# A change to a kernel

A Trainium2 kernel in raw Bass. Each change is traced through the code before it is run; then its result is given, and at the end why.

## The inputs

The reference program's inputs, by name, type and shape:

~~~text
dense_ctx: float32 [2048, 16]
ids: int32 [2048, 8]
tbl_0: float32 [1250, 1024]
tbl_1: float32 [1000, 1024]
tbl_2: float32 [1250, 1024]
tbl_3: float32 [12500, 1024]
tbl_4: float32 [1000, 1024]
tbl_5: float32 [1250, 1024]
tbl_6: float32 [12500, 1024]
tbl_7: float32 [1250, 1024]
W_top1: float32 [1040, 512]
b_top1: float32 [512]
W_top2: float32 [512, 256]
b_top2: float32 [256]
W_top3: float32 [256, 1]
L0_rec_Wn1: float32 [1024, 1024]
L0_rec_bn1: float32 [1024]
L0_rec_Wn2: float32 [1024, 1024]
L0_rec_bn2: float32 [1024]
L0_rec_Wa1: float32 [2048, 1024]
L0_rec_ba1: float32 [1024]
L0_rec_Wa2: float32 [1024, 1024]
L0_rec_ba2: float32 [1024]
L0_rec_Wo1: float32 [2048, 1024]
L0_rec_bo1: float32 [1024]
L0_rec_Wo2: float32 [1024, 1024]
L0_rec_bo2: float32 [1024]
L0_rec_not_idx: int32 [2]
L0_rec_and_pairs: int32 [2, 2]
L0_rec_or_pairs: int32 [1, 2]
~~~

## The kernel

This version passes the check below. Parts that the changes do not touch are left out, as marked.

~~~python
from contextlib import ExitStack
import numpy as np
import concourse.bass as bass
from concourse import mybir
B, F, H = 2048, 8, 1024
D, M1, M2 = 16, 512, 256
TABLE_ROWS = [1250, 1000, 1250, 12500, 1000, 1250, 12500, 1250]
TABLE_START = [sum(TABLE_ROWS[:f]) for f in range(F)]
ALL_ROWS = sum(TABLE_ROWS)
NOTS, AND_PAIRS, OR_PAIRS = 2, 2, 1
P = 128
KT = H // P
MT1, MT2 = M1 // P, M2 // P
BLOCK = 512
BLOCKS = B // BLOCK
RT = BLOCK // P
TILES = B // P
HALF = H // 2
SLOTS = 2 * (AND_PAIRS + OR_PAIRS)
C_NOT = 0
C_PX = C_NOT + NOTS
C_PT = C_PX + SLOTS
C_ALL = C_PT + SLOTS
COLS = C_ALL + F
# ... lines 25 to 32 left out
RING = 4
G_FOLD = 2 * KT
G_NOT = NOTS * 2 * KT
G_AND = AND_PAIRS * KT + MT1
G_OR = KT + 2 * MT1
G0_NOT = G_FOLD
G0_AND = G0_NOT + BLOCKS * G_NOT
G0_OR = G0_AND + BLOCKS * G_AND
# ... lines 41 to 47 stand in the diff
SEEN = F * RT
SPLIT_NOT = 1 + BLOCKS * NOTS * KT
SPLIT_AND = SPLIT_NOT + BLOCKS * AND_PAIRS * KT
PAIR_SLICES, SLICE = 2 * KT, 2 * H
IN_N2, IN_FA, IN_FO, IN_WT = KT, 2 * KT, 2 * KT + KT // 2, 3 * KT
X_BN1, X_BA1, X_BO1, X_N1, X_N2, X_FA, X_FO, X_WT, X_ROW, X_JOB, X_ALL = 0, 1, 2, 3, 4, 5, 6, 7, 8, 10, 12
U_N1, U_N2, U_FA, U_FO, U_WT, U_X, U_H, U_ALL, U_RA, U_RO, U_REM, U_JOB = 0, 1, 2, 3, 4, 5, 7, 9, 10, 11, 12, 13
# ... lines 55 to 58 left out
def build(nc, table, ids, fields, consts, smalls, bn2, wn1, wn2, pair_w, w2ta, w2to, wt1, wt1d,
# ... lines 60 to 64 left out
    with ctx:
        def sb(name, shape, dt=fp32):
            return ctx.enter_context(nc.sbuf_tensor(name, shape, dt))
        def sem(name):
            return ctx.enter_context(nc.semaphore(name))
        def dram(name, shape, dt=fp32):
            return nc.dram_tensor(name, shape, dt, kind="Internal").ap()
        t_rows = dram("t_rows", (NOTS * B, H))
        and_dram = dram("and_dram", (BLOCKS * P, MT1 * BLOCK))
        pair_split = dram("pair_split", (PAIR_SLICES, P, 2 * SLICE), fp16)
# ... lines 75 to 78 left out
        W = sb("W", [P, 16 * 2 * H], fp16)
# ... lines 80 to 83 left out
        rows = sb("rows", [P, 2, H])
# ... lines 85 to 93 left out
        idx = sb("idx", [P, TILES + RT, COLS], i32)
        stage = sb("stage", [P, 2, RT, COLS], i32)
        part_max = sb("part_max", [P, 16])
        all_max = sb("all_max", [P, 16])
# ... lines 98 to 109 left out
        W_not = W[:, :].rearrange("p (s h n) -> p s h n", s=16, h=2)
        W_pair = W[:, :].rearrange("p (s h n) -> p s h n", s=KT, h=2)
        Fs = Fw[:, :].rearrange("p (s h n) -> p s h n", s=KT // 2, h=2)
# ... lines 113 to 115 left out
        def as_rows(slot):
            return X[:, slot, :, :, :].rearrange("p h k n -> p (h k n)").bitcast(fp32)
# ... lines 118 to 123 stand in the diff
        Fos = X[:, 3, :, :, :].rearrange("p h k n -> p (h k n)").rearrange("p (s h n) -> p s h n", s=KT // 2, h=2)
        rem_area = as_rows(3).rearrange("p (s n) -> p s n", n=H)
        rem_sum, rem_t = rem_area[:, 0, :], [rem_area[:, 1 + j, :] for j in range(NOTS)]
        rem_acc = Wt[:, :].bitcast(fp32).rearrange("p (s n) -> p s n", n=H)
        wt2s = rem_area[:, 3, :].rearrange("p (k n) -> p k n", k=MT1)
        t_out = acc[:, :, :].rearrange("p m n -> p (m n)").rearrange("p (s n) -> p s n", n=H)
# ... lines 130 to 133 left out
        wt1ds, dens = side[0:D, 0, :], side[0:D, 1, :]
        mm = ctx.enter_context(nc.psum_tensor("mm", [P, RING, BLOCK], fp32))
        tp = ctx.enter_context(nc.psum_tensor("tp", [P, 2, BLOCK], fp32))
        tl = ctx.enter_context(nc.psum_tensor("tl", [P, 2, BLOCK], fp32))
# ... lines 138 to 140 left out
        fo_out, fo_in = sem("fo_out"), sem("fo_in")
        wn1_in, wn2_in = sem("wn1_in"), sem("wn2_in")
        slice_in = [sem(f"slice_in{m}") for m in range(KT)]
        job_read, job_stored = sem("job_read"), sem("job_stored")
        top_in, dense_in, and_in, and_out = sem("top_in"), sem("dense_in"), sem("and_in"), sem("and_out")
# ... lines 146 to 148 left out
        idx_ready, bvec_ready = sem("idx_ready"), sem("bvec_ready")
        staged, pool_holds = sem("staged"), sem("pool_holds")
        sp_holds = sem("sp_holds")
        max_asked, max_known = sem("max_asked"), sem("max_known")
        scaled = sem("scaled")
        slot_scaled = sem("slot_scaled")
        job_scaled = sem("job_scaled")
        copy_done, hi_done, lo_done = sem("copy_done"), sem("hi_done"), sem("lo_done")
        job_hi, job_lo = sem("job_hi"), sem("job_lo")
        not_in = [sem(f"not_in{s}") for s in range(RT)]
        seen_in = [sem(f"seen_in{s}") for s in range(2)]
# ... lines 160 to 165 stand in the diff
        rem_step, rem_summed = sem("rem_step"), sem("rem_summed")
        mm_full = sem("mm_full")
        act_freed = sem("act_freed")
# ... lines 169 to 172 left out
        turned = [sem("turned_a"), sem("turned_b")]
        high = [sem("high_a"), sem("high_b")]
        taken = [sem("taken_a"), sem("taken_b")]
        tl_full, tl_freed = sem("tl_full"), sem("tl_freed")
        h1_ready = sem("h1_ready")
        c1_ready, y_ready = sem("c1_ready"), sem("y_ready")
        acc_step = sem("acc_step")
        block = ctx.enter_context(nc.Block())
        @block.sync
        def _(sp):
# ... lines 183 to 188 left out
            for n in range(G_FOLD):
# ... lines 190 to 192 left out
                sp.dma_start(fold_w[:, n % RING, :, :].rearrange("p k m -> p (k m)"), w[n % KT]).then_inc(fold_in[n % RING], 16)
                if n == 1:
                    sp.dma_start(W[:, 0:KT * 2 * H].bitcast(fp32), wn1).then_inc(wn1_in, 16)
                if n == RING:
                    sp.dma_start(W[:, KT * 2 * H:2 * KT * 2 * H].bitcast(fp32), wn2).then_inc(wn2_in, 16)
                    sp.dma_start(bnb, bn2.partition_broadcast(P)).then_inc(bn2_in, 16)
                    for q, s in enumerate(t_stored + [and_out, y_out, job_stored] + rem_stored):
                        sp.dma_start(token[q:q + 1, :], consts[0:1, 0:P]).then_inc(s, 16)
            sp.wait_ge(lo_done, IN_FO + KT // 2)
            sp.dma_start(fo_split, X[:, 3, :, :, :].rearrange("p h k n -> p (h k n)")).then_inc(fo_out, 16)
# ... lines 203 to 221 stand in the diff
                                     t_out[:, bt % 2, :]).then_inc(t_stored[bt % 2], 16)
                    rem_store(i, 2 * j + 1)
            sp.wait_ge(job_stored, 16 * (1 + PAIR_SLICES))
            def pair_slice(m, q):
                sp.dma_start(W_pair[:, m, :, :].rearrange("p h n -> p (h n)"), pair_split[q]).then_inc(slice_in[m], 16)
# ... lines 227 to 269 left out
        def _(pool):
            def hold(what, value):
                pool.wait_ge(what, value)
                pool.sem_inc(pool_holds, 1)
            def gather(dst, source, bound, index):
                return pool.indirect_dma_start(dst, None, source, bass.IndirectOffsetOnAxis(ap=index, axis=0),
                                               bounds_check=bound, oob_is_err=False)
            def pair_row(tile, slot, buf, n, i=None, per=0):
                gather(rows[:, buf, :], table, ALL_ROWS - 1,
                       stage[:, tile // RT, tile % RT, C_PX + slot:C_PX + slot + 1]).then_inc(x_in[buf], 16)
                hold(x_in[buf], 16 * (n + 1) if i is None else i * per + 16 * (n + 1))
                gather(rows[:, buf, :], t_rows, NOTS * B - 1,
                       stage[:, tile // RT, tile % RT, C_PT + slot:C_PT + slot + 1]).then_inc(row_in[buf], 16)
            def over_partitions(c, n, asked, i=None, per=0):
                hold(max_asked, asked if i is None else i * per + asked)
                pool.partition_all_reduce(all_max[:, c:c + n], part_max[:, c:c + n], channels=P,
                                          reduce_op=MAX).then_inc(max_known, 1)
            hold(idx_ready, 1)
            for t in range(RT):
# ... lines 289 to 296 stand in the diff
                    hold(not_in[t], i * (16 * NOTS) + 16)
                hold(seen_done, i * SEEN + 1)
                pool.tensor_copy(stage[:, 0, :, :], idx[:, bass.ds(i * RT, RT), :]).then_inc(staged, 1)
                pool.tensor_copy(stage[:, 1, :, :], idx[:, bass.ds(i * RT + RT, RT), :]).then_inc(staged, 1)
                hold(staged, i * 2 + 2)
                for j in range(NOTS):
                    asked = 5 + 3 * j
                    for t in range(RT):
# ... lines 305 to 314 stand in the diff
                            hold(seen_done, i * SEEN + 1)
                        else:
# ... lines 317 to 361 stand in the diff
            pe.wait_ge(wt_in, 16)
            def turn(src, r, i=None, per=0):
                for h in range(2):
                    if i is not None or r:
                        pe.wait_ge(taken[h], r if i is None else i * per + r)
                    for k in range(KT // 2):
                        kk = h * (KT // 2) + k
                        last = pe.transpose(tp[:, h, k * P:(k + 1) * P], src[:, kk * P:(kk + 1) * P], ident)
                    last.then_inc(turned[h], 1)
            def products(bank, pairs):
                n = 0
                for a, b in pairs:
                    for pa, pb in ((0, 0), (0, 1), (1, 0)):
                        last = pe.matmul(bank, a(pa), b(pb), start=(n == 0), stop=(n == 3 * len(pairs) - 1))
                        n += 1
                return last
            for n in range(G_FOLD):
                pe.wait_ge(fold_in[n % RING], 16 * (n // RING + 1))
                if n >= RING:
                    pe.wait_ge(act_freed, n - RING + 1)
                for k in range(KT):
                    last = pe.matmul(mm[:, n % RING, :], fold_w[:, n % RING, k, :], T32[:, k, :],
                                     start=(k == 0), stop=(k == KT - 1))
                last.then_inc(mm_full, 1)
            pe.wait_ge(bvec_ready, 1)
            for m in range(MT1):
# ... lines 388 to 397 stand in the diff
                        pe.wait_ge(taken[h], i * R_NOT + (R0_NOT + j * RT))
                    if j == 0:
                        pe.wait_ge(lo_done, IN_N2)
                    for m in range(KT):
                        g = G0_NOT + j * 2 * KT + m
                        pe.wait_ge(act_freed, i * G_NOT + (g - RING + 1))
# ... lines 404 to 406 left out
                    if j == 0:
                        pe.wait_ge(lo_done, IN_N2 + KT)
                    for bt in range(RT):
# ... lines 410 to 413 left out
                        for nh in range(2):
                            g = G0_NOT + j * 2 * KT + KT + 2 * bt + nh
                            pe.wait_ge(act_freed, i * G_NOT + (g - RING + 1))
# ... lines 417 to 424 left out
            def top_group(bank, m, weights, x):
                return products(mm[:, bank, :],
# ... lines 427 to 434 stand in the diff
                        pe.wait_ge(taken[h], i * R_AND + (R0_AND + pair * 2 * RT))
                    for m in range(KT):
                        g = G0_AND + pair * KT + m
                        pe.wait_ge(slice_in[m], 16)
# ... lines 439 to 459 stand in the diff
                for m in range(KT):
                    pe.wait_ge(slice_in[m], 32)
                    if m < RING:
                        pe.wait_ge(dve_freed, i * (2 * MT1) + (MT1 + m + 1))
                    else:
                        pe.wait_ge(act_freed, i * KT + (G0_OR + m - RING + 1))
                    pair_group(m % RING, m, 0).then_inc(mm_full, 1)
                    if m % 2:
                        pe.wait_ge(rem_summed, i * RT + (m // 2 + 2))
                        turn(rem_sum, R0_OR + m // 2, i, R_OR)
                pe.wait_ge(h_split, i * KT + (SPLIT_AND + KT))
# ... lines 471 to 476 stand in the diff
                        if n < RING:
                            pe.wait_ge(act_freed, i * KT + (G0_OR + KT - RING + n + 1))
# ... lines 479 to 489 stand in the diff
                    pe.wait_ge(tl_freed, i * T_OR + (MT1 + m))
                    for k in range(MT1):
                        last = pe.matmul(tl[:, m % 2, :], wt2s[:, k, m * P:(m + 1) * P], acc[:, k, :],
                                         start=(k == 0), stop=(k == MT1 - 1))
                    last.then_inc(tl_full, 1)
                pe.wait_ge(tl_freed, i * T_OR + (MT1 + MT2 + 1))
                for k in range(MT2):
                    last = pe.matmul(tl[0:1, 0, :], small[:, S_W3 + k:S_W3 + k + 1], tmp[:, k, :],
                                     start=(k == 0), stop=(k == MT2 - 1))
                last.then_inc(tl_full, 1)
        @block.scalar
        def _(act):
            A = nc.scalar.activation
            def take(r, slot, t, scale, i=None, per=0):
                for h in range(2):
                    act.wait_ge(turned[h], (r if i is None else i * per + r) + 1)
                    A(X[:, slot, 0, h * KT // 2:(h + 1) * KT // 2, t * P:(t + 1) * P],
                      tp[:, h, :].rearrange("p (k b) -> p k b", k=KT // 2),
                      ACT.Copy, scale=up[:, scale:scale + 1]).then_inc(high[h], 1)
            def fold_out(n):
                act.wait_ge(mm_full, n + 1)
                dst = F32[:, n, :] if n < KT else Fo32[:, n - KT, :]
                A(dst, mm[:, n % RING, :], ACT.Copy).then_inc(act_freed, 1)
# ... lines 513 to 519 left out
            def slice_of(n):
# ... lines 521 to 523 left out
                src, c, base, ready = ((Fs, U_FA, IN_FA, 3) if n < IN_FO else
                                       (Fos, U_FO, IN_FO, 5) if n < IN_WT else (Ts, U_WT, IN_WT, 5))
                v = src[:, n - base, :, :]
                return v[:, 0, :], v.rearrange("p h n -> p (h n)").bitcast(fp32), c, ready
            def split(n):
                hi, whole, scale, ready = slice_of(n)
                split_in_place(n, hi, whole, scale, ready)
# ... lines 531 to 544 stand in the diff
            act.wait_ge(tl_full, 1)
            for n in range(IN_FO, IN_WT + KT // 2):
                split(n)
            act.wait_ge(fo_out, 16)
            def job(i, c):
                act.wait_ge(job_scaled, i * 4 + (c + 1))
                act.wait_ge(job_stored, i * 64 + 16 * (c + 1))
                A(job_out[:, 0, :], job_in_f, ACT.Copy,
                  scale=up[:, U_JOB + c % 2:U_JOB + c % 2 + 1]).then_inc(job_hi, 1)
            with act.Fori(0, BLOCKS) as i:
                for j in range(NOTS):
                    for m in range(KT):
# ... lines 557 to 559 left out
                        for dst in (Hb[:, 0, m, :], tmp[:, m % 2, :]):
# ... lines 561 to 568 stand in the diff
                        act.wait_ge(t_stored[bt % 2], i * (16 * NOTS * RT // 2) + 16 * (1 + j * RT // 2 + bt // 2))
                        for nh in range(2):
                            g = G0_NOT + j * 2 * KT + KT + 2 * bt + nh
# ... lines 572 to 582 stand in the diff
                        g = G0_AND + pair * KT + m
# ... lines 584 to 586 left out
                        for dst in dsts:
                            last = A(dst, mm[:, g % RING, :], ACT.Relu, bias=b_pair[:, 0, m:m + 1],
                                     scale=u_pair[:, m:m + 1])
                        last.then_inc(act_freed, 1)
                        n = pair * 2 * RT + m
                        take(R0_AND + n, 2 * (1 - pair) + m // RT, m % RT, U_ALL, i, R_AND)
                act.wait_ge(and_out, i * 16 + 16)
                for m in range(MT1):
                    g = G0_AND + AND_PAIRS * KT + m
# ... lines 596 to 603 stand in the diff
                    if m == 0:
                        act.wait_ge(y_ready, i + 1)
                    act.wait_ge(h_split, i * KT + (SPLIT_AND + m - 1))
                    for dst in (Hb[:, 0, m, :], tmp[:, m % 2, :]):
                        last = A(dst, mm[:, m % RING, :], ACT.Relu, bias=b_pair[:, 1, m:m + 1],
                                 scale=u_pair[:, KT + m:KT + m + 1])
                    last.then_inc(act_freed, 1)
                    if m % 2:
                        take(R0_OR + m // 2, 2, m // 2, U_REM, i, R_OR)
                for m in range(MT1):
                    for n in (2 * m, 2 * m + 1):
                        take(R0_OR + RT + n, n // RT, n % RT, U_ALL, i, R_OR)
                    act.wait_ge(acc_step, i * (3 * MT1) + (3 * m + 3))
                    A(acc[:, m, :], acc[:, m, :], ACT.Relu, bias=c1[:, m:m + 1]).then_inc(h1_ready, 1)
                for m in range(MT2):
                    act.wait_ge(tl_full, i * T_OR + (1 + MT1 + m + 1))
                    A(tmp[:, m, :], tl[:, m % 2, :], ACT.Relu,
                      bias=small[:, S_T2 + m:S_T2 + m + 1]).then_inc(tl_freed, 1)
                act.wait_ge(tl_full, i * T_OR + (1 + T_OR))
                A(acc[0:1, 0, :], tl[0:1, 0, :], ACT.Copy).then_inc(y_ready, 1)
                act.wait_ge(y_ready, i + 2)
                act.sem_inc(tl_freed, 1)
        @block.vector
        def _(dve):
            V = nc.vector
            steps = [0]
            def step(ins, i=None, per=0):
                steps[0] += 1
                ins.then_inc(dve_step, 1)
                dve.wait_ge(dve_step, steps[0] if i is None else i * per + steps[0])
# ... lines 634 to 642 left out
            at = [TILES * F + F]
# ... lines 644 to 711 left out
            step(V.tensor_scalar(valid, eq[:, 0, :], -1.0, 1.0, ALU.mult, ALU.add))
# ... lines 713 to 719 stand in the diff
                                   in1=bvec[:, :], op0=ALU.mult, op1=ALU.add).then_inc(bvec_ready, 1)
            asked = [0]
            def largest(dst, src):
                return V.tensor_reduce(dst, src, AX.X, ALU.max, apply_absolute_value=True)
            def col(t, c):
                return t[:, c:c + 1]
            def scale_from(c, value, i=None, per=0):
                step(V.tensor_scalar(col(down, c), value, LEAST, None, ALU.max), i, per)
                step(V.tensor_scalar(col(down, c).bitcast(i32), col(down, c).bitcast(i32), EXPONENT, None,
                                     ALU.bitwise_and), i, per)
                step(V.tensor_scalar(col(down, c), col(down, c), 2.0 ** -14, None, ALU.mult), i, per)
                step(V.reciprocal(col(up, c), col(down, c)), i, per)
            def sized(c, slices):
                for n, v in enumerate(slices):
                    largest(col(piece, n), v).then_inc(dve_step, 1)
                    steps[0] += 1
                dve.wait_ge(dve_step, steps[0])
                step(V.tensor_reduce(col(part_max, c), piece[:, 0:len(slices)], AX.X, ALU.max))
            def ask():
                asked[0] += 1
                dve.sem_inc(max_asked, 1)
            def f32_slices(v, n):
                return [v[:, s, :, :].rearrange("p h n -> p (h n)").bitcast(fp32) for s in n]
            def split_scale(n):
                return U_N1 if n < IN_N2 else U_N2 if n < IN_FA else U_FA if n < IN_FO else U_FO if n < IN_WT else U_WT
            def lo_in_place(n, v):
                dve.wait_ge(hi_done, n + 1)
                V.scalar_tensor_tensor(out=v[:, 1, :], in0=copied[n % 2], scalar=col(up, split_scale(n)), in1=v[:, 0, :],
                                       op0=ALU.mult, op1=ALU.subtract).then_inc(lo_done, 1)
# ... lines 749 to 751 left out
            sized(X_N1, f32_slices(W_not, range(KT)))
            ask()
            dve.wait_ge(max_known, 1)
# ... lines 755 to 778 stand in the diff
                step(V.scalar_tensor_tensor(out=bound, in0=col(all_max, X_ROW + j), scalar=col(u, V_BOUND),
                                            in1=col(all_max, X_BN1), op0=ALU.mult, op1=ALU.add), i, per)
                scale_from(U_H + j, bound, i, per)
                step(V.tensor_scalar(b_not[:, j, :], small[:, S_N1:S_N1 + KT], col(up, U_H + j), None, ALU.mult), i, per)
                step(V.scalar_tensor_tensor(out=col(u, V_NOT1 + j), in0=col(up, U_H + j), scalar=col(down, U_X + j),
                                            in1=col(down, U_N1), op0=ALU.mult, op1=ALU.mult), i, per)
                step(V.tensor_tensor(col(u, V_NOT2 + j), col(down, U_H + j), col(down, U_N2), ALU.mult), i, per)
                dve.sem_inc(slot_scaled, 1)
            for t in range(RT):
# ... lines 788 to 795 stand in the diff
                    dve.wait_ge(high[h], (r if i is None else i * per + r) + 1)
                    V.scalar_tensor_tensor(out=X[:, slot, 1, half, t * P:(t + 1) * P],
                                           in0=tp[:, h, :].rearrange("p (k b) -> p k b", k=KT // 2),
                                           scalar=col(up, scale),
                                           in1=X[:, slot, 0, half, t * P:(t + 1) * P],
                                           op0=ALU.mult, op1=ALU.subtract).then_inc(taken[h], 1)
            for t in range(RT):
                take(t, 0, t, U_X)
            dve.wait_ge(tl_full, 1)
            V.scalar_tensor_tensor(out=c1[:, :], in0=tl[:, 0, 0:MT1], scalar=invc[:, 0:1],
                                   in1=small[:, S_T1:S_T1 + MT1], op0=ALU.mult, op1=ALU.add).then_inc(c1_ready, 1)
# ... lines 807 to 839 left out
            with dve.Fori(0, BLOCKS) as i:
                for j in range(NOTS):
                    def ask_for(k):
                        dve.sem_inc(max_asked, 1)
                    def known(k):
                        dve.wait_ge(max_known, i * (3 * NOTS) + (5 + 3 * j + k + 1))
# ... lines 846 to 854 stand in the diff
                        dve.sem_inc(job_scaled, 1)
                    def job_rest(c):
                        dve.wait_ge(job_hi, i * 4 + (c + 1))
                        V.scalar_tensor_tensor(out=job_out[:, 1, :], in0=job_in_f, scalar=col(up, U_JOB + c % 2),
# ... lines 859 to 882 stand in the diff
                            V.scalar_tensor_tensor(out=mm[:, g % RING, :], in0=mm[:, g % RING, :],
# ... lines 884 to 889 stand in the diff
                    step(V.tensor_tensor(col(field_run, 0), col(field_run, 0), col(part_max, X_ALL), ALU.max), i, PER)
            assert steps[0] - base == NOT_STEPS, steps[0] - base
            steps[0] = base + BLOCKS * NOT_STEPS
            step(V.tensor_copy(col(part_max, X_ALL), col(field_run, 0)))
            dve.sem_inc(max_asked, 1)
# ... lines 895 to 900 stand in the diff
                step(V.tensor_scalar(bound, bound, x_all, float(2 * H), ALU.mult, ALU.mult))
                step(V.tensor_tensor(bound, bound, col(all_max, bias), ALU.add))
                step(V.tensor_scalar(bound, bound, float(pairs_n), None, ALU.mult))
                scale_from(c, bound)
                step(V.tensor_scalar(b_pair[:, k, :], small[:, s:s + KT], col(up, c), None, ALU.mult))
                step(V.tensor_scalar(u_pair[:, k * KT:(k + 1) * KT], slice_down[:, k * KT:(k + 1) * KT],
                                     col(down, U_ALL), col(up, c), ALU.mult, ALU.mult))
            step(V.tensor_scalar(col(rowmax, 0), x_all, float(F), None, ALU.mult))
            scale_from(U_REM, col(rowmax, 0))
# ... lines 910 to 917 stand in the diff
                        g = G0_AND + pair * KT + m
                        if pair == 0:
                            hidden_lo(m, g + 1, i, G_AND)
                        else:
                            t, p0 = tmp[:, m % 2, :], 3 * m
                            dve.wait_ge(act_freed, i * G_AND + (g + 1))
# ... lines 924 to 927 left out
                            V.tensor_copy(Hb[:, 0, m, :], t).then_inc(pair_step, 1)
# ... lines 929 to 941 stand in the diff
                            dve.wait_ge(rem_t_in[j], i * (16 * RT) + 16 * (t + 1))
                            V.scalar_tensor_tensor(out=rem_sum, in0=rem_t[j], scalar=col(rem_w, F + j), in1=rem_sum,
# ... lines 944 to 949 stand in the diff
                    for q, c in enumerate((V_TOPO, V_TOPR)):
                        n = 2 * m + q
                        dve.wait_ge(mm_full, i * G_OR + (G0_OR + KT + n + 1))
                        V.scalar_tensor_tensor(out=acc[:, m, :], in0=mm[:, n % RING, :], scalar=col(u, c),
# ... lines 954 to 966 stand in the diff
def by_partition(w):
# ... lines 968 to 1008 left out
~~~

## The check

Each version is built for the chip and then run in the instruction-level simulator with its race detector on. The run must end, and the outputs must be finite and agree with the reference within bounds. A version can fail by a data race, a semaphore race, a deadlock, NaN or inf, wrong values, a read of memory that it has not written, or a refusal by the build. The simulator fills memory that was never written with NaN and refuses most reads of bytes that still belong to an earlier tile.

## Change 1, to the kernel above

~~~diff
--- before.py
+++ after.py
@@ -41,7 +41,7 @@
 R_NOT, R_AND, R_OR = NOTS * RT, 2 * AND_PAIRS * RT, 3 * RT
 R0_NOT = RT
 R0_AND = R0_NOT + BLOCKS * R_NOT + 2 * RT
-R0_OR = R0_AND + BLOCKS * R_AND + 2 * RT
+R0_OR = R0_AND + BLOCKS * R_AND
 T_OR = MT1 + MT2 + 1
 T_STORES = 16 * (1 + BLOCKS * NOTS * RT // 2)
 R_STORES = 16 * (1 + BLOCKS * RT // 2)
@@ -118,6 +118,7 @@
         scr = as_rows(0)
         fold_w = as_rows(1).rearrange("p (s k m) -> p s k m", s=RING, k=KT)
         not_rows = as_rows(2).rearrange("p (s n) -> p s n", n=H)
+        first_rows = [as_rows(2 + n // RT)[:, n % RT * H:(n % RT + 1) * H] for n in range(2 * RT)]
         job_in_f = as_rows(3)[:, 0:SLICE]
         job_out = as_rows(3)[:, SLICE:2 * SLICE].bitcast(fp16).rearrange("p (h n) -> p h n", h=2)
         Fo32 = as_rows(3).rearrange("p (k n) -> p k n", k=KT)
@@ -160,6 +161,7 @@
         seen_done = sem("seen_done")
         x_in = [sem(f"x_in{s}") for s in range(2)]
         row_in = [sem(f"row_in{s}") for s in range(2)]
+        first_in = [sem(f"first_in{n}") for n in range(2 * RT)]
         wt_out, wt_back = sem("wt_out"), sem("wt_back")
         rem_stored = [sem(f"rem_stored{s}") for s in range(2)]
         rem_in, rem_t_in = sem("rem_in"), [sem(f"rem_t_in{j}") for j in range(NOTS)]
@@ -203,19 +205,25 @@
             sp.wait_ge(fo_out, 16)
             sp.wait_ge(lo_done, IN_WT + KT // 2)
             sp.dma_start(wt_split, Wt[:, :]).then_inc(wt_out, 16)
+            def job_load(i, c):
+                sp.wait_ge(job_lo, i * 4 + (c + 1))
+                sp.dma_start(job_in_f, pair_w[bass.ds(i * 4 + c, 1), :, :].rearrange("a p n -> (a p) n")).then_inc(job_read, 16)
+            def job_store(i, c):
+                sp.wait_ge(job_lo, i * 4 + (c + 2))
+                sp.dma_start(pair_split[bass.ds(i * 4 + c, 1), :, :].rearrange("a p n -> (a p) n"),
+                             job_out.rearrange("p h n -> p (h n)")).then_inc(job_stored, 16)
             def rem_store(i, t):
                 sp.wait_ge(seen_done, i * SEEN + (1 + (t + 1) * F))
                 sp.dma_start(rem_rows[bass.ds(i * BLOCK + t * P, P), :], rem_acc[:, t % 2, :]).then_inc(rem_stored[t % 2], 16)
             with sp.Fori(0, BLOCKS) as i:
                 for j in range(NOTS):
-                    for c in (2 * j, 2 * j + 1):
-                        sp.wait_ge(job_lo, i * 4 + (c + 1))
-                        sp.dma_start(job_in_f, pair_w[bass.ds(i * 4 + c, 1), :, :].rearrange("a p n -> (a p) n")).then_inc(job_read, 16)
-                        sp.wait_ge(job_lo, i * 4 + (c + 2))
-                        sp.dma_start(pair_split[bass.ds(i * 4 + c, 1), :, :].rearrange("a p n -> (a p) n"),
-                                     job_out.rearrange("p h n -> p (h n)")).then_inc(job_stored, 16)
+                    job_load(i, 2 * j)
+                    job_store(i, 2 * j)
+                    job_load(i, 2 * j + 1)
                     rem_store(i, 2 * j)
                     for bt in range(RT):
+                        if bt == 1:
+                            job_store(i, 2 * j + 1)
                         g = G0_NOT + j * 2 * KT + KT + 2 * bt + 1
                         sp.wait_ge(act_freed, i * G_NOT + (g + 1))
                         sp.dma_start(t_rows[bass.ds(i * BLOCK + (j * B + bt * P), P), :],
@@ -289,8 +297,8 @@
                 gather(not_rows[:, t, :], table, ALL_ROWS - 1, idx[:, t, C_NOT:C_NOT + 1]).then_inc(not_in[t], 16)
             over_partitions(X_BN1, 4, 1)
             over_partitions(X_N2, 1, 2)
-            over_partitions(X_FA, 1, 3)
-            over_partitions(X_ROW, 1, 4)
+            over_partitions(X_ROW, 1, 3)
+            over_partitions(X_FA, 1, 4)
             over_partitions(X_FO, 2, 5)
             with pool.Fori(0, BLOCKS) as i:
                 for t in range(RT):
@@ -305,10 +313,12 @@
                         hold(turned[1], i * R_NOT + (j * RT + t + 1))
                         gather(not_rows[:, t, :], table, ALL_ROWS - 1,
                                stage[:, j, t, C_NOT + 1 - j:C_NOT + 2 - j]).then_inc(not_in[t], 16)
+                    if j == 0:
+                        hold(lo_done, IN_WT + KT // 2)
                     for k in range(SEEN // NOTS):
-                        if k in (0, 3, 6):
-                            col = (X_JOB, X_JOB + 1, X_ROW + 1 - j)[k // 3]
-                            over_partitions(col, 1, asked + k // 3 + 1, i, 3 * NOTS)
+                        for q, (at, c) in enumerate(((4, X_JOB), (7, X_ROW + 1 - j), (9, X_JOB + 1))):
+                            if k == at:
+                                over_partitions(c, 1, asked + q + 1, i, 3 * NOTS)
                         n = j * (SEEN // NOTS) + k
                         t, f = n // F, n % F
                         if n < 2:
@@ -317,45 +327,40 @@
                             hold(seen_done, i * SEEN + n)
                         gather(seen[n % 2], table, ALL_ROWS - 1,
                                stage[:, 0, t, C_ALL + f:C_ALL + f + 1]).then_inc(seen_in[n % 2], 16)
-            over_partitions(X_ALL, 1, 5 + 3 * NOTS * BLOCKS + 1)
+            for n in range(2 * RT):
+                if n < RT:
+                    hold(turned[1], R0_AND - 3 * RT + n + 1)
+                if n == RT:
+                    over_partitions(X_ALL, 1, 5 + 3 * NOTS * BLOCKS + 1)
+                    hold(job_stored, 16 * (1 + PAIR_SLICES))
+                gather(first_rows[n], table, ALL_ROWS - 1,
+                       idx[:, n % RT, C_PX + n // RT:C_PX + n // RT + 1]).then_inc(first_in[n], 16)
             for s in range(2):
                 hold(t_stored[s], T_STORES)
-            for t in range(RT):
-                hold(not_in[t], 16 * (1 + NOTS * BLOCKS))
-            pool.tensor_copy(stage[:, 0, :, :], idx[:, 0:RT, :]).then_inc(staged, 1)
-            hold(staged, 2 * BLOCKS + 1)
             for n in range(2 * RT):
-                if n >= 2:
-                    hold(turned[1], R0_AND - 2 * RT + n - 1)
-                pair_row(n % RT, n // RT, n % 2, n // 2)
+                hold(first_in[n], 16)
+                gather(first_rows[n], t_rows, NOTS * B - 1,
+                       idx[:, n % RT, C_PT + n // RT:C_PT + n // RT + 1]).then_inc(first_in[n], 16)
             with pool.Fori(0, BLOCKS) as i:
-                for s in range(2):
-                    hold(row_in[s], i * (16 * R_AND // 2) + 16 * RT)
+                hold(turned[1], i * R_AND + R0_AND)
                 pool.tensor_copy(stage[:, 0, :, :], idx[:, bass.ds(i * RT, RT), :]).then_inc(staged, 1)
                 pool.tensor_copy(stage[:, 1, :, :], idx[:, bass.ds(i * RT + RT, RT), :]).then_inc(staged, 1)
-                hold(staged, i * 2 + (2 * BLOCKS + 3))
+                hold(staged, i * 2 + (2 * BLOCKS + 2))
                 for n in range(R_AND):
                     hold(turned[1], i * R_AND + (R0_AND + n - 1))
                     pair = 1 - n // (2 * RT)
                     pair_row((1 - pair) * RT + n % RT, 2 * pair + n // RT % 2, n % 2,
-                             RT + n // 2, i, 16 * R_AND // 2)
-            used = RT + BLOCKS * R_AND // 2
-            for s in range(2):
-                hold(row_in[s], 16 * used)
-            pool.tensor_copy(stage[:, 0, :, :], idx[:, 0:RT, :]).then_inc(staged, 1)
-            hold(staged, 4 * BLOCKS + 2)
-            for n in range(2 * RT):
-                hold(turned[1], R0_OR - 2 * RT + n - 1)
-                pair_row(n % RT, 2 * AND_PAIRS + n // RT, n % 2, used + n // 2)
+                             n // 2, i, 16 * R_AND // 2)
+            used = BLOCKS * R_AND // 2
             with pool.Fori(0, BLOCKS) as i:
                 for s in range(2):
-                    hold(row_in[s], i * (16 * RT) + 16 * (used + RT))
+                    hold(row_in[s], i * (16 * RT) + 16 * used)
                 pool.tensor_copy(stage[:, 0, :, :], idx[:, bass.ds(i * RT, RT), :]).then_inc(staged, 1)
                 pool.tensor_copy(stage[:, 1, :, :], idx[:, bass.ds(i * RT + RT, RT), :]).then_inc(staged, 1)
-                hold(staged, i * 2 + (4 * BLOCKS + 4))
+                hold(staged, i * 2 + (4 * BLOCKS + 2))
                 for n in range(2 * RT):
                     hold(turned[1], i * R_OR + (R0_OR + (RT if n > 1 else 0) + n - 1))
-                    pair_row(RT + n % RT, 2 * AND_PAIRS + n // RT, n % 2, used + RT + n // 2, i, 16 * RT)
+                    pair_row(RT + n % RT, 2 * AND_PAIRS + n // RT, n % 2, used + n // 2, i, 16 * RT)
         @block.tensor
         def _(pe):
             pe.wait_ge(consts_in, 16)
@@ -388,10 +393,11 @@
                 for k in range(KT):
                     last = pe.matmul(tl[:, 0, m:m + 1], T32[:, k, m * P:(m + 1) * P], bvec[:, k:k + 1],
                                      start=(k == 0), stop=(k == KT - 1))
-            last.then_inc(tl_full, 1)
-            for t in range(RT):
-                pe.wait_ge(not_in[t], 16)
-                turn(not_rows[:, t, :], t)
+                if m == MT1 - 1:
+                    last.then_inc(tl_full, 1)
+                if m < RT:
+                    pe.wait_ge(not_in[m], 16)
+                    turn(not_rows[:, m, :], m)
             with pe.Fori(0, BLOCKS) as i:
                 for j in range(NOTS):
                     for h in range(2):
@@ -427,8 +433,8 @@
                                 [(lambda h, k=k: weights[:, k // 2, h, (k % 2) * M1 + m * P:(k % 2) * M1 + (m + 1) * P],
                                   lambda h, k=k: x[:, h, k, :]) for k in range(KT)])
             for n in range(2 * RT):
-                pe.wait_ge(row_in[n % 2], 16 * (n // 2 + 1))
-                turn(rows[:, n % 2, :], R0_AND - 2 * RT + n)
+                pe.wait_ge(first_in[n], 32)
+                turn(first_rows[n], R0_AND - 2 * RT + n)
             with pe.Fori(0, BLOCKS) as i:
                 for pair in range(AND_PAIRS):
                     for h in range(2):
@@ -439,21 +445,15 @@
                         pe.wait_ge(act_freed, i * G_AND + (g - RING + 1))
                         pair_group(g % RING, m, 2 * pair).then_inc(mm_full, 1)
                         n = pair * 2 * RT + m
-                        pe.wait_ge(row_in[n % 2], i * (16 * R_AND // 2) + 16 * (RT + n // 2 + 1))
+                        pe.wait_ge(row_in[n % 2], i * (16 * R_AND // 2) + 16 * (n // 2 + 1))
                         turn(rows[:, n % 2, :], R0_AND + n, i, R_AND)
                 pe.wait_ge(h_split, i * (2 * KT) + (SPLIT_NOT + 2 * KT))
                 for m in range(MT1):
                     g = G0_AND + AND_PAIRS * KT + m
                     pe.wait_ge(act_freed, i * G_AND + (g - RING + 1))
                     top_group(g % RING, m, Fs, Hb).then_inc(mm_full, 1)
-            used = RT + BLOCKS * R_AND // 2
-            for n in range(2 * RT):
-                pe.wait_ge(row_in[n % 2], 16 * (used + n // 2 + 1))
-                turn(rows[:, n % 2, :], R0_OR - 2 * RT + n)
+            used = BLOCKS * R_AND // 2
             pe.wait_ge(act_freed, G0_OR)
-            pe.wait_ge(fo_in, 16)
-            pe.wait_ge(top_in, 32)
-            pe.wait_ge(wt_back, 16)
             with pe.Fori(0, BLOCKS) as i:
                 for h in range(2):
                     pe.wait_ge(taken[h], i * R_OR + R0_OR)
@@ -471,6 +471,9 @@
                 for h in range(2):
                     pe.wait_ge(taken[h], i * R_OR + (R0_OR + RT))
                 pe.wait_ge(dense_in, i * 16 + 16)
+                pe.wait_ge(top_in, 32)
+                pe.wait_ge(fo_in, 16)
+                pe.wait_ge(wt_back, 16)
                 for m in range(MT1):
                     for q, (weights, x) in enumerate(((Fs, Hb), (Ts, X[:, 2, :, :, :]))):
                         n = 2 * m + q
@@ -479,11 +482,11 @@
                         else:
                             pe.wait_ge(dve_freed, i * (2 * MT1) + (2 * MT1 + n - RING + 1))
                         top_group(n % RING, m, weights, x).then_inc(mm_full, 1)
-                    pe.wait_ge(tl_freed, i * T_OR + max(m, 1))
-                    pe.matmul(tl[:, m % 2, :], wt1ds[:, m * P:(m + 1) * P], dens,
-                              start=True, stop=True).then_inc(tl_full, 1)
-                    for n in (2 * m, 2 * m + 1):
-                        pe.wait_ge(row_in[n % 2], i * (16 * RT) + 16 * (used + RT + n // 2 + 1))
+                        if q:
+                            pe.wait_ge(tl_freed, i * T_OR + max(m, 1))
+                            pe.matmul(tl[:, m % 2, :], wt1ds[:, m * P:(m + 1) * P], dens,
+                                      start=True, stop=True).then_inc(tl_full, 1)
+                        pe.wait_ge(row_in[n % 2], i * (16 * RT) + 16 * (used + n // 2 + 1))
                         turn(rows[:, n % 2, :], R0_OR + RT + n, i, R_OR)
                 pe.wait_ge(h1_ready, i * MT1 + MT1)
                 for m in range(MT2):
@@ -531,14 +534,12 @@
             for n in range(RING):
                 fold_out(n)
             for n in range(KT):
-                split(n)
+                split(2 * n)
+                split(2 * n + 1)
                 fold_out(RING + n)
-            for n in range(KT):
-                split(KT + n)
-                if n < RING:
-                    fold_out(RING + KT + n)
-            for n in range(IN_FA, IN_FO):
-                split(n)
+            for n in range(RING):
+                split(IN_FA + n)
+                fold_out(RING + KT + n)
             act.wait_ge(slot_scaled, 1)
             for t in range(RT):
                 take(t, 0, t, U_X)
@@ -561,8 +562,8 @@
                             last = A(dst, mm[:, g % RING, :], ACT.Relu, bias=b_not[:, j, m:m + 1],
                                      scale=u[:, V_NOT1 + j:V_NOT1 + j + 1])
                         last.then_inc(act_freed, 1)
-                        if m in (2, 5):
-                            job(i, 2 * j + m // 3)
+                        if m == 4:
+                            job(i, 2 * j)
                     act.wait_ge(slot_scaled, i * NOTS + (j + 2))
                     for bt in range(RT):
                         take(R0_NOT + j * RT + bt, 1 - j, bt, U_X + 1 - j, i, R_NOT)
@@ -572,11 +573,14 @@
                             act.wait_ge(biased, i * (NOTS * KT) + (j * KT + 2 * bt + nh + 1))
                             A(t_out[:, bt % 2, nh * HALF:(nh + 1) * HALF], mm[:, g % RING, :],
                               ACT.Tanh).then_inc(act_freed, 1)
+                        if bt == 0:
+                            job(i, 2 * j + 1)
             for s in range(2):
                 act.wait_ge(t_stored[s], T_STORES)
             act.wait_ge(scaled, 6)
             for n in range(2 * RT):
                 take(R0_AND - 2 * RT + n, n // RT, n % RT, U_ALL)
+            act.wait_ge(scaled, 7)
             with act.Fori(0, BLOCKS) as i:
                 for pair in range(AND_PAIRS):
                     for m in range(KT):
@@ -596,8 +600,6 @@
                     act.wait_ge(mm_full, i * G_AND + (g + 1))
                     A(acc[:, m, :], mm[:, g % RING, :], ACT.Copy,
                       scale=u[:, V_TOPA:V_TOPA + 1]).then_inc(act_freed, 1)
-            for n in range(2 * RT):
-                take(R0_OR - 2 * RT + n, n // RT, n % RT, U_ALL)
             with act.Fori(0, BLOCKS) as i:
                 for m in range(KT):
                     act.wait_ge(mm_full, i * G_OR + (G0_OR + m + 1))
@@ -713,7 +715,11 @@
             step(V.tensor_tensor(e2[:, 1, :], e2[:, 1, :], valid, ALU.mult))
             step(V.tensor_reduce(rem_w[:, F:F + NOTS], e2, AX.X, ALU.add))
             step(V.tensor_copy(idx[:, 0:TILES, :], idxf))
-            V.tensor_copy(idx[:, TILES:TILES + RT, :], idxf[:, 0:RT, :]).then_inc(idx_ready, 1)
+            step(V.tensor_copy(idx[:, TILES:TILES + RT, :], idxf[:, 0:RT, :]))
+            for c in (C_PX, C_PT):
+                last = V.tensor_copy(idx[:, TILES:TILES + RT, c:c + 2],
+                                     idxf[:, 0:RT, c + 2 * AND_PAIRS:c + 2 * AND_PAIRS + 2])
+            last.then_inc(idx_ready, 1)
             dve.wait_ge(smalls_in, 16)
             step(V.tensor_scalar(bvec[:, :], small[:, S_A2:S_A2 + KT], float(AND_PAIRS), None, ALU.mult))
             V.scalar_tensor_tensor(out=bvec[:, :], in0=small[:, S_O2:S_O2 + KT], scalar=float(OR_PAIRS),
@@ -755,24 +761,12 @@
             scale_from(U_N1, col(all_max, X_N1))
             dve.sem_inc(scaled, 1)
             step(V.tensor_scalar(col(u, V_BOUND), col(all_max, X_N1), float(H), None, ALU.mult))
-            for n in range(KT):
-                lo_in_place(n, W_not[:, n, :, :])
             dve.wait_ge(wn2_in, 16)
             sized(X_N2, f32_slices(W_not, range(KT, 2 * KT)))
             ask()
             dve.wait_ge(max_known, 2)
             scale_from(U_N2, col(all_max, X_N2))
             dve.sem_inc(scaled, 1)
-            for n in range(KT, 2 * KT):
-                lo_in_place(n, W_not[:, n, :, :])
-            dve.wait_ge(act_freed, KT)
-            sized(X_FA, f32_slices(Fs, range(KT // 2)))
-            ask()
-            dve.wait_ge(max_known, 3)
-            scale_from(U_FA, col(all_max, X_FA))
-            dve.sem_inc(scaled, 1)
-            for n in range(KT // 2):
-                lo_in_place(IN_FA + n, Fs[:, n, :, :])
             def slot_scales(j, i=None, per=0):
                 scale_from(U_X + j, col(all_max, X_ROW + j), i, per)
                 bound = col(piece, 15)
@@ -788,8 +782,18 @@
                 dve.wait_ge(not_in[t], 16)
             sized(X_ROW, [not_rows[:, t, :] for t in range(RT)])
             ask()
+            dve.wait_ge(max_known, 3)
+            slot_scales(0)
+            for n in range(2 * KT):
+                lo_in_place(n, W_not[:, n, :, :])
+            dve.wait_ge(act_freed, KT)
+            sized(X_FA, f32_slices(Fs, range(KT // 2)))
+            ask()
             dve.wait_ge(max_known, 4)
-            slot_scales(0)
+            scale_from(U_FA, col(all_max, X_FA))
+            dve.sem_inc(scaled, 1)
+            for n in range(KT // 2):
+                lo_in_place(IN_FA + n, Fs[:, n, :, :])
             def take(r, slot, t, scale, i=None, per=0):
                 for h in range(2):
                     half = slice(h * KT // 2, (h + 1) * KT // 2)
@@ -846,9 +850,9 @@
                     def job_max(c):
                         dve.wait_ge(job_read, i * 64 + 16 * (c + 1))
                         step(largest(col(part_max, X_JOB + c % 2), job_in_f), i, PER)
-                        ask_for(c % 2)
+                        ask_for(2 * (c % 2))
                     def job_scale(c):
-                        known(c % 2)
+                        known(2 * (c % 2))
                         scale_from(U_JOB + c % 2, col(all_max, X_JOB + c % 2), i, PER)
                         step(V.tensor_copy(slice_max[:, bass.ds(i * 4 + c, 1)], col(all_max, X_JOB + c % 2)), i, PER)
                         step(V.tensor_copy(slice_down[:, bass.ds(i * 4 + c, 1)], col(down, U_JOB + c % 2)), i, PER)
@@ -859,24 +863,28 @@
                                                in1=job_out[:, 0, :], op0=ALU.mult, op1=ALU.subtract).then_inc(job_lo, 1)
                     for m in range(KT):
                         hidden_lo(m, G0_NOT + j * 2 * KT + m + 1, i, G_NOT)
-                        if m in (0, 3):
-                            job_max(2 * j + m // 3)
-                        if m in (1, 4):
-                            job_scale(2 * j + m // 3)
-                        if m in (2, 5):
-                            job_rest(2 * j + m // 3)
+                        if m == 2:
+                            job_max(2 * j)
+                        if m == 3:
+                            job_scale(2 * j)
+                        if m == 4:
+                            job_rest(2 * j)
                         if m == 5:
                             for t in range(RT):
                                 dve.wait_ge(not_in[t], i * (16 * NOTS) + 16 * (j + 2))
                                 step(largest(col(rowmax, t), not_rows[:, t, :]), i, PER)
                             step(V.tensor_reduce(col(part_max, X_ROW + 1 - j), rowmax[:, 0:RT], AX.X, ALU.max), i, PER)
-                            ask_for(2)
+                            ask_for(1)
                         if m == 6:
-                            known(2)
+                            known(1)
                             slot_scales(1 - j, i, PER)
+                        if m == KT - 1:
+                            job_max(2 * j + 1)
                         see(i, j * (SEEN // NOTS) + m)
                     for bt in range(RT):
                         take(R0_NOT + j * RT + bt, 1 - j, bt, U_X + 1 - j, i, R_NOT)
+                        if bt == 1:
+                            job_rest(2 * j + 1)
                         for nh in range(2):
                             g = G0_NOT + j * 2 * KT + KT + 2 * bt + nh
                             dve.wait_ge(mm_full, i * G_NOT + (g + 1))
@@ -884,6 +892,8 @@
                                                    scalar=col(u, V_NOT2 + j), in1=bnb[:, nh * HALF:(nh + 1) * HALF],
                                                    op0=ALU.mult, op1=ALU.add).then_inc(biased, 1)
                             see(i, j * (SEEN // NOTS) + KT + 2 * bt + nh)
+                        if bt == 0:
+                            job_scale(2 * j + 1)
                     dve.wait_ge(seen_done, i * SEEN + (1 + (j + 1) * (SEEN // NOTS)))
                     step(V.tensor_reduce(col(part_max, X_ALL), piece[:, 0:SEEN // NOTS - 1], AX.X, ALU.max), i, PER)
                     step(V.tensor_tensor(col(part_max, X_ALL), col(part_max, X_ALL), col(field_run, 1), ALU.max), i, PER)
@@ -895,6 +905,9 @@
             dve.wait_ge(max_known, 5 + 3 * NOTS * BLOCKS + 1)
             x_all = col(all_max, X_ALL)
             scale_from(U_ALL, x_all)
+            dve.sem_inc(scaled, 1)
+            for n in range(2 * RT):
+                take(R0_AND - 2 * RT + n, n // RT, n % RT, U_ALL)
             for c, bias, k, pairs_n, s in ((U_RA, X_BA1, 0, AND_PAIRS, S_A1), (U_RO, X_BO1, 1, OR_PAIRS, S_O1)):
                 bound = col(rowmax, 0)
                 step(V.tensor_reduce(bound, slice_max[:, k * KT:(k + 1) * KT], AX.X, ALU.max))
@@ -910,8 +923,6 @@
             for dst, a, b in ((V_TOPA, U_RA, U_FA), (V_TOPO, U_RO, U_FO), (V_TOPR, U_REM, U_WT)):
                 step(V.tensor_tensor(col(u, dst), col(down, a), col(down, b), ALU.mult))
             dve.sem_inc(scaled, 1)
-            for n in range(2 * RT):
-                take(R0_AND - 2 * RT + n, n // RT, n % RT, U_ALL)
             with dve.Fori(0, BLOCKS) as i:
                 for pair in range(AND_PAIRS):
                     for m in range(KT):
@@ -929,13 +940,11 @@
                             dve.wait_ge(pair_step, i * (3 * KT) + (p0 + 3))
                             V.tensor_tensor(Hb[:, 1, m, :], t, Hb[:, 0, m, :], ALU.subtract).then_inc(h_split, 1)
                         take(R0_AND + pair * 2 * RT + m, 2 * (1 - pair) + m // RT, m % RT, U_ALL, i, R_AND)
-            for n in range(2 * RT):
-                take(R0_OR - 2 * RT + n, n // RT, n % RT, U_ALL)
             dve.wait_ge(c1_ready, 1)
             with dve.Fori(0, BLOCKS) as i:
                 for m in range(KT):
                     hidden_lo(m, G0_OR + m + 1, i, KT)
-                    if m % 2:
+                    if m % 2 == 0:
                         t = m // 2
                         dve.wait_ge(rem_in, i * (16 * RT) + 16 * (t + 1))
                         for j in range(NOTS):
@@ -944,6 +953,7 @@
                                                    op0=ALU.mult, op1=ALU.add).then_inc(rem_step, 1)
                             dve.wait_ge(rem_step, i * (NOTS * RT) + (NOTS * t + j + 1))
                         dve.sem_inc(rem_summed, 1)
+                    else:
                         take(R0_OR + m // 2, 2, m // 2, U_REM, i, R_OR)
                 dve.wait_ge(and_in, i * 16 + 16)
                 for m in range(MT1):
@@ -954,13 +964,15 @@
                                                in1=acc[:, m, :], op0=ALU.mult, op1=ALU.add).then_inc(acc_step, 1)
                         dve.wait_ge(acc_step, i * (3 * MT1) + (3 * m + q + 1))
                         dve.sem_inc(dve_freed, 1)
+                        if q == 0:
+                            take(R0_OR + RT + n, n // RT, n % RT, U_ALL, i, R_OR)
                     dve.wait_ge(tl_full, i * T_OR + (1 + m + 1))
                     V.scalar_tensor_tensor(out=acc[:, m, :], in0=acc[:, m, :], scalar=invc[:, 0:1],
                                            in1=tl[:, m % 2, :], op0=ALU.mult, op1=ALU.add).then_inc(acc_step, 1)
                     dve.wait_ge(acc_step, i * (3 * MT1) + (3 * m + 3))
                     dve.sem_inc(tl_freed, 1)
-                    for n in (2 * m, 2 * m + 1):
-                        take(R0_OR + RT + n, n // RT, n % RT, U_ALL, i, R_OR)
+                    n = 2 * m + 1
+                    take(R0_OR + RT + n, n // RT, n % RT, U_ALL, i, R_OR)
 def weight_slices(w):
     k, m = w.shape
     return np.ascontiguousarray(w.reshape(k // P, P, m // P, P).transpose(2, 1, 0, 3)).reshape(m // P, P, k)
~~~

### Trace

1. Hunks, in order.
 - Constants: `R0_OR` loses `2 * RT`. Values: R_NOT 8, R_AND 16, R_OR 12, R0_NOT 4, R0_AND 44, R0_OR 116 to 108.
 - Names: `first_rows` (X slots 2 and 3 as eight rows) and eight semaphores `first_in`.
 - sync: jobs split into `job_load`/`job_store`; the odd job's store moves to `bt == 1`.
 - pool start: X_ROW is third, X_FA fourth. NOT loop: `hold(lo_done, 28)`, maxima at k = 4, 7, 9.
 - pool AND/OR: prologue gathers go to `first_rows`, indexed from `idx`; the OR prologue is gone; `used` is 32.
 - tensor: `tl` column products interleave with four turns; prologue uses `first_in`; OR waits move; turns interleave.
 - scalar: order of splits and folds, job places, `scaled` 7, no OR prologue.
 - vector: `idx` tail columns, early scales, job places, takes.

2. Tail of `idx`. The AND loop's n >= 8 rows are tile `RT + n % RT`, slots 0 and 1, written to X slots 0 and 1. At i=3 `stage[:, 1]` is `idx[:, 16:20]`. Is that OR data? The new copy writes `C_PX:C_PX+2` and `C_PT:C_PT+2` from columns +4 and +5, which are OR slots 0 and 1 of block 0. The full tail copy is a `step`, so the overwrite is ordered. The OR loop itself reads slots 4 and 5, untouched. Both sets use `U_ALL`. The removed OR prologue is therefore replaced by the last AND rows.

3. Turn counts. Before the NOT loop 4, in it 32, prologue 8: 44 = R0_AND. AND adds 64: 108 = R0_OR. OR r = 108+m//2, then 112+n; the next trip starts at 120 = 108+12. All agree.

4. Early vector and scalar order. Vector asks: N1 group, N2, ROW, FA; pool answers 1, 2, 3, 4 the same way. Can ACT and DVE block each other? ACT does `fold_out(0..3)`, then splits 0 and 1. `slice_of`'s W lines and `split_in_place` are left out. DVE's first `lo_in_place` needs `wn2_in`, `not_in` and max_known 3. `wn2` is issued at SP n=4, and PE's first four folds wait for nothing that ACT frees. The not-row gathers need only `idx_ready`. `slot_scales(0)` reads `down[U_N1]` and `down[U_N2]`, both set before it. ACT's split 16 waits scaled 3, which DVE gives after lo 15 and `act_freed` 8; `fold_out(7)` came after split 7. Folds total 4+8+4 = 16. Closed.

5. PE `tl` products. m=0, turn 0, m=1, turn 1, where turn 1 waits `taken` 1. Do the takers wait on `tl_full`, which now comes at m=3? ACT runs `take(t, 0, t, U_X)` four times before `act.wait_ge(tl_full, 1)`, and DVE likewise. No cycle. The turns write `tp`, not `tl`; each column group is finished before the next `start`. `T32`'s definition is left out; its overwrite by the Wt split is still behind `tl_full`.

6. Jobs, i=0, j=0. SP loads 0 at job_lo 1 and stores at 2. DVE: max at m=2, scale at m=3, rest at m=4; ACT job after m=4. SP then loads job 1 (job_lo 2 again), before its `rem_store` wait on seen_done 9. DVE m=7: `job_max(1)` waits job_read 32, then see 7. Job 1: scale ends DVE bt 0, ACT's job ends its bt 0, DVE `job_rest` follows take bt 1, and SP stores before its bt 1 wait. ACT's take bt 1 comes after its job, whose scale needs nothing of bt 1. ACT bt 2 needs t_stored[0], issued at SP bt 0. No cycle; the second j repeats it with job_lo 3, 4, 5.

7. Pool maxima. k=4 follows gather 3, which needs see 1; DVE asked at m=2 and waits at m=3 before see 3. k=7 follows gather 6, needing see 4; asked at m=5, awaited at m=6. k=9 follows gather 8, needing see 6; asked at m=7 before see 7. DVE's see 9 needs gather 9, which only awaits that request and see 7. Request order is 0, 1, 2 on both sides. `hold(lo_done, 28)` is met before DVE enters its loop.

8. `first_rows[0..3]` are the not-row buffers. Pool holds turned[1] 33..36. The last NOT turns are r = 32..35, counts 33..36, so PE has read each row. DVE also reads them at m=5: is that read ordered? Pool already held seen_done i*32+31 before gather 31, meaning see 29, later than m=5 in DVE order. Closed.

9. `first_rows[4..7]` lie on `job_in_f` and `job_out`. `hold(job_stored, 272)` = 16*(1+16): all stores have landed, and each follows `job_lo`, so loads, ACT reads and DVE reads are past. A slot is 8192 fp16 = 4096 fp32 = 4H, exactly four rows. The second gather per row holds first_in 16 and PE waits 32. The Trainium skill says a DMA that reads or rewrites an earlier one's bytes needs its completion semaphore; the hold supplies it. `t_rows` reads stand behind T_STORES.

10. Who next writes slots 2 and 3? AND pair 0 takes, after turned 45; PE's eight prologue turns precede it. Prologue takes write slots 0 and 1: PE's NOT readers come before those turns. DVE takes follow `scale_from(U_ALL)`, and `scaled` 6 releases ACT; bounds finish before 7, which ACT awaits before its first Relu of the AND loop. No cycle: DVE's eight takes need only ACT's `high`.

11. `stage` before AND. The copies now follow turned 44+16i. Could seen gathers 30 and 31 still read indices? The prologue turns need DVE takes, which follow see 31, which awaited both. For i>0 PE awaited every row_in before its last turn. staged: 8+2 = 10 at i=0, 16 at the end; OR wants 18. Row counts: 8 per buffer a block, 32 = `used`; OR adds 4 each trip, matching 16*RT.

12. Buffer reuse in AND: n=0 holds 43, n=2 holds 45, meaning r=44 is turned. OR n=2 holds 113, r=112. Both right, at i=1 too: n=0 needs 119 and previous r=118.

13. OR top loop. PE: group 0, turn 0, group 1, dense, turn 1. DVE: acc q=0, take 0, acc q=1, tl, take 1. Turn 1 awaits taken of row 0, which DVE gives before needing group 1. DVE's tl_full comes before turn 1 on PE. ACT takes both rows, then awaits acc_step 3m+3, given before DVE's take 1. At m=2, n=4 awaits the release of n=0. tl bank 0 at m=2 waits i*7+2, after m=0 was freed. Closed.

14. OR first half: DVE sums at even m and takes at odd m. At m=2 it needs rem t=1 loaded over `rem_sum`; turn 0 was taken at m=1. SP's load waits are left out. Nothing printed makes them depend on a later DVE step.

15. Moved waits `top_in`, `fo_in`, `wt_back` precede the first printed use of Fs, Ts and `wt2s` in OR. The pair groups use W under slice_in 32. SP's gates for these loads are left out; whether one rests on R0_OR cannot be seen, and `act_freed, G0_OR` remains on PE.

16. Weighing: no fault follows from the printed lines. The riskiest new access is the gather into `first_rows[4..7]` over the job buffers, closed by `hold(job_stored, 16 * (1 + PAIR_SLICES))`; next is the last AND row set serving OR, closed by the tail copy of `idx`. The residual risk is in SP's unseen loads. The forecast is a pass.

Verdict before the run: it passes the check (chance of passing: 84 in 100).

### Result

The version failed with a semaphore race.

~~~text
SemaphoreRace: Activation (I-5594) increments semaphore 187:tl_freed from 5 to 6 and is not ordered after PE (I-4670)'s wait for it >= 5, which can be met by DVE (I-7355) (incremented it to 5) and also by this update: on hardware the wait may pass after either.
~~~

## Trying a fix

The message names `tl_freed` in the OR loop. PE's wait for 5 is the one before product `m == 1` with `wt2s`; DVE's step to 5 is `dve.sem_inc(tl_freed, 1)` at m=3; Activation's step from 5 to 6 likely releases product 0. Activation awaits only that product, which PE issues before waiting for 5. Before the change, DVE made step 5 ahead of `take` of n=6, so PE's `turn` of n=7, awaiting `taken`, ordered it. The new `if q == 0:` take puts n=6 ahead of step 5, and `h1_ready` proves only `acc_step`, which DVE sees before that step. Activation's step can thus stand in for DVE's. A repair can order step 5 before product 0. Raising PE's first wait does it and keeps the interleaved takes. No other printed semaphore shows this slip.

~~~diff
--- before.py
+++ after.py
@@ -491,5 +491,5 @@
                 pe.wait_ge(h1_ready, i * MT1 + MT1)
                 for m in range(MT2):
-                    pe.wait_ge(tl_freed, i * T_OR + (MT1 + m))
+                    pe.wait_ge(tl_freed, i * T_OR + (MT1 + 1))
                     for k in range(MT1):
                         last = pe.matmul(tl[:, m % 2, :], wt2s[:, k, m * P:(m + 1) * P], acc[:, k, :],
~~~

PE now waits for count 5 before product 0, so Activation's step to 6 follows that wait and all DVE steps that it counts. The repeated wait at m=1 is safe because its counted steps precede Activation's. DVE reaches step 5 after `tl_full` 5, which PE gave earlier, so no cycle arises. Per-block counts stay 7. The remaining risk is another fault hidden behind this one, mostly in the load gates on SP that are left out. Chance of passing: 86 in 100.

The patched version passed the check.

The pass, not repeated on a chip, confirms that the added order cures the race. It does not test the first wait alone against the one at m=1, which now repeats it. Product 0 gives up its start at count 4, where the raised wait holds it for DVE's last count, though `h1_ready` already waits for DVE's last `acc_step`. A wait for the same count in ACT, ahead of its second-layer loop, would also serve. That DVE's step at m=3 is the fifth rests on one increment of `tl_freed` ahead of the OR loop. The lines that make it are left out, but PE's first wait, for `max(m, 1)`, needs it and the message's counts agree with it.

## Why change 1 failed

An increment that a wait did not count is safe when it is ordered after the wait or after the increments counted. This is a settled rule for waits for at least a count. The take of row 2m after the `sem_inc` supplied the second order before the change.

By the code only the checker objects: `h1_ready` 4 already implies that DVE's last read of `tl` completed, because the Trainium skill's PSUM page says engine-attached increments fire on completion.

The trace in hindsight. Step 13 went wrong. It noted that ACT "takes both rows, then awaits acc_step 3m+3, given before DVE's take 1" and wrote "Closed", having tested only for a cycle, for the release of the `mm` bank at m=2 and for reuse of `tl` bank 0. It never asked which order the old place of DVE's take had supplied. It also stopped before the second-layer loop, so `pe.wait_ge(tl_freed, i * T_OR + (MT1 + m))` was never set against its two incrementing engines.

The printed code was enough: ACT's path back through `tl_full`, `h1_ready` and `acc_step` never meets DVE's last `sem_inc`, and PE's turn of row 7 awaits `taken` only up to row 6, whose take now comes before it.

Step 16's claim that no fault follows from the printed lines falls with it. The step 13 findings that no cycle arises and that bank 0 is freed in time do hold.

To carry over. When a take is moved ahead of a `sem_inc`, find every path that used the take to imply the increment. For each wait on a semaphore that two engines raise, check that an increment it is not meant to count is ordered after the wait or after every increment that it counts.
